# A change to a kernel

A Trainium2 kernel in raw Bass. Each change is traced through the code before it is run; then its result is given, and at the end why.

## The inputs

From the reference program:

~~~python
kernel_name = 'mk_macaron_d1_jaxref_r8_6294f9'
~~~

The reference program's inputs, by name, type and shape:

~~~text
L0_attn_u: float32 [2, 1024, 512]
L0_attn_Lambda_ri: float32 [64, 2]
L0_attn_p_ri: float32 [64, 2]
L0_attn_q_ri: float32 [64, 2]
L0_attn_Vc_ri: float32 [64, 64, 2]
L0_attn_Ct_ri: float32 [1, 64, 2]
L0_attn_Bp: float32 [64, 1]
L0_attn_D: float32 [1]
L0_attn_log_step: float32 [1]
L0_ffn_gate_q: int32 [1376, 512]
L0_ffn_gate_scale: float32 [1376]
L0_ffn_gate_A: float32 [512, 32]
L0_ffn_gate_B: float32 [32, 1376]
L0_ffn_up_q: int32 [1376, 512]
L0_ffn_up_scale: float32 [1376]
L0_ffn_up_A: float32 [512, 32]
L0_ffn_up_B: float32 [32, 1376]
L0_ffn_down_q: int32 [512, 1376]
L0_ffn_down_scale: float32 [512]
L0_ffn_down_A: float32 [1376, 32]
L0_ffn_down_B: float32 [32, 512]
~~~

## The kernel

This version passes the check below. Parts that the changes do not touch are left out, as marked.

~~~python
from contextlib import ExitStack
import concourse.bass as bass
from concourse import mybir
ALU = mybir.AluOpType
ACT = mybir.ActivationFunctionType
F32, F16, I32 = mybir.dt.float32, mybir.dt.float16, mybir.dt.int32
P = 128
Q_ZERO, Q_STEP, LR_SCALE, EPS = 7.5, 0.005, 0.02, 1e-5
Z_SCALE = 2.0 ** 9
A_SCALE = B_SCALE = 2.0 ** 8
P_SCALE = 2.0 ** 4
# ... lines 12 to 17 stand in the diff
    I = gq_d.shape[1]
    R = b_d.shape[0] // 4
    NS = state_d.shape[0]
    KH = H // P
    M = -(-I // P)
    LAST = I - (M - 1) * P
    SUBS = T // P
    TILES = T // 512
    N2 = 2 * TILES
    TS = 4
    L = H
    HH = H // 2
    HALF = HH + 2 * R
# ... lines 31 to 44 left out
    with ExitStack() as ctx:
        def sb(name, shape, dt=F32):
            return ctx.enter_context(nc.sbuf_tensor(name, shape, dt))
        def sem(name):
            return ctx.enter_context(nc.semaphore(name))
# ... lines 50 to 58 left out
        X = sb("X", [P, SUBS, H])
        w = sb("w", [P, 16, I], F16)
        gw, uw = w[:, GATE1:GATE1 + KH, :], w[:, UP1:UP1 + KH, :]
        dw = sb("dw", [P, M, H + 2 * R], F16)
        a_w = sb("a_w", [P, KH, 4 * R], F16)
        gb_w = sb("gb_w", [P, I], F16)
        ub_w = sb("ub_w", [P, I], F16)
        db_w = sb("db_w", [P, H], F16)
        scales = sb("scales", [P, 2, M])
# ... lines 68 to 72 left out
        work = sb("work", [P, 4096])
        ring = sb("ring", [P, 7552])
        PT = sb("PT", [P, 2, 512], F16)
        PdT = sb("PdT", [P, 512], F16)
        p_stack = sb("p_stack", [P, 2, 2, 4, R], F16)
        pd_stack = sb("pd_stack", [P, 2, 4, R], F16)
# ... lines 79 to 82 left out
        minus_half = sb("minus_half", [P, SUBS])
        c_stats = sb("c_stats", [P, 6])
        c_meanvar = sb("c_meanvar", [P, 2])
        c_nmean = sb("c_nmean", [P, SUBS])
        c_bias = sb("c_bias", [P, SUBS])
        c_veps = sb("c_veps", [P, SUBS])
        c_rstd = sb("c_rstd", [P, SUBS])
# ... lines 90 to 110 left out
        def view(flat, start, n, *free, dt=F32):
            size = 1
            for d in free:
                size *= d
            words = size if dt != F16 else size // 2
            piece = flat[0:n, start:start + words]
            if dt != F32:
                piece = piece.bitcast(dt)
            if len(free) > 1:
                dims = "abcd"[:len(free)]
                piece = piece.rearrange(f"p ({' '.join(dims)}) -> p {' '.join(dims)}",
                                        **dict(zip(dims[1:], free[1:])))
            return piece
        xT = view(xT_all, 0, P, 2, 14, HH, dt=F16)
        zs = view(zs_all, 0, P, 7, HH)
        z16 = view(z16_all, 0, P, 2, 2, 7, HH, dt=F16)
        xT_plain = view(xT_all, 0, P, 2, KH, 512, dt=F16)
        zs_plain = view(zs_all, 0, P, 2, H)
        z16_plain = view(z16_all, 0, P, TS, 2, H, dt=F16)
        hT = view(hT_all, 0, P, M, 2, 512, dt=F16)
        t_up = [view(work, 1024 * s, P, 2, HH) for s in range(2)]
        t_gate = [view(work, 1024 * s + 512, P, 2, HH) for s in range(2)]
# ... lines 133 to 139 stand in the diff
        gq_raw = view(ring, 0, P, KH, I, dt=I32)
        up_raw = [view(hT_all, m0 * 512, P, KH, min(m1 * P, I) - m0 * P, dt=I32) for m0, m1 in CHUNKS]
        DQ = 7
        dq_early = [view(ring, KH * I, P, 4, H, dt=I32), view(xT_all, 2048, P, DQ - 4, H, dt=I32)]
        dq_late = view(ring, 0, P, M - DQ, H, dt=I32)
        def dq_raw(m):
            return dq_early[0][:, m, :] if m < 4 else dq_early[1][:, m - 4, :] if m < DQ else dq_late[:, m - DQ, :]
        omega = view(ring, 2048, NS, 3, L)
        den, dsq, res = (view(ring, at, NS, 2, L) for at in (3584, 4608, 5632))
        tab = view(ring, 0, P, 2, KH, L)
        phase, ptmp, toep = view(ring, 4096, P, 2, KH, P), view(ring, 5120, P, 2, P), view(ring, 5376, P, L)
        cz16 = view(ring, 0, P, TS, 2, H, dt=F16)
        czs = view(ring, 2048, P, 2, H)
        czT = view(ring, 3072, P, TS, 2, KH, P, dt=F16) if False else \
            ring[:, 3072:3072 + TS * H].bitcast(F16).rearrange("p (j a k t) -> p j a k t", j=TS, a=2, k=KH)
        toep16, dsum = view(ring, 5888, P, 2, L, dt=F16), view(ring, 6656, P, H)
        s_x = [sem(f"x_sub{j}_loaded") for j in range(TS)]
        s_xrest = [sem(f"x_rest_part{c}_loaded") for c in range(2)]
        s_q = [sem(f"gate_up_chunk{c}_loaded") for c in range(len(CHUNKS))]
        s_dq = [sem(f"down_part{c}_loaded") for c in range(2)]
        s_scale_in = sem("gate_up_scales_loaded")
        s_step_in = sem("log_step_and_d_loaded")
        s_lr = sem("low_rank_a_loaded")
        s_lrb = [sem(f"low_rank_b_{g}_loaded") for g in ("gate", "up")]
        s_lrd = sem("low_rank_down_loaded")
        s_kin = sem("s4_inputs_loaded")
        s_omega = sem("omega_loaded")
        s_tab = sem("tables_loaded")
        s_released = sem("transpose_released")
        s_out = sem("out_stored")
        s_const = sem("constants_ready")
        s_ident = sem("identities_ready")
        s_gcast = sem("gate_cast")
# ... lines 173 to 175 left out
        s_scales = sem("scales_ready")
        s_ahi = sem("low_rank_a_hi_ready")
        s_aw = sem("low_rank_a_ready")
        s_bhi = [sem(f"low_rank_b_{g}_hi_ready") for g in ("gate", "up")]
        s_bw = sem("low_rank_b_ready")
# ... lines 181 to 200 left out
        class Ffn:
            def __init__(self):
# ... lines 203 to 226 left out
                self.dl_mm, self.dsum, self.x_out = s("dl_mm"), s("dsum"), s("x_updated")
# ... lines 228 to 245 left out
        def _(sp):
            for j in range(TS):
                sp.dma_start(X[:, j, :], x_v[:, j, :]).then_inc(s_x[j], 16)
            gq_v = gq_d.rearrange("(k p) i -> p k i", p=P)
            uq_v = uq_d.rearrange("(k p) i -> p k i", p=P)
            for c, (m0, m1) in enumerate(CHUNKS):
# ... lines 252 to 260 stand in the diff
            sp.dma_start(d_scale[:, :], ds_d.partition_broadcast(P)).then_inc(s_lrd, 16)
            for part, (m0, m1) in zip(dq_early, ((0, 4), (4, DQ))):
# ... lines 263 to 268 stand in the diff
                         dq_d[DQ * P:(M - 1) * P, :].rearrange("(m p) h -> p m h", p=P)).then_inc(s_dq[1], 16)
            sp.dma_start(dq_late[0:LAST, M - 1 - DQ, :], dq_d[(M - 1) * P:I, :]).then_inc(s_dq[1], 16)
            sp.dma_start(omega, omega_d.partition_broadcast(NS)).then_inc(s_omega, 16)
            def p_transpose(n, i):
                cols = slice(sub(n, i) * P, sub(n, i) * P + P)
                sp.wait_ge(f.p_stack, n * TS + i + 1)
                if n <= FAST:
                    sp.wait_ge(f.ul_mm, n * M)
                else:
                    sp.wait_ge(f.lr_up, block(n, 0))
                sp.sem_inc(s_released, 1)
                sp.dma_start(PT[:, :, cols], p_stack[:, i % 2, :, :, :].rearrange("p g a r -> p (g a r)"),
                             transpose=True).then_inc(f.PT[i % 2], 16)
            def x_transposes(n):
                for j in range(TS):
                    sp.wait_ge(f.z16, n * TS + j + 1)
                    sp.sem_inc(s_released, 1)
                    sp.dma_start(xT_plain[:, :, :, j * P:(j + 1) * P].rearrange("p a k t -> p (a k) t"),
                                 z16_plain[:, j, :, :].rearrange("p a h -> p (a h)"), transpose=True)\
                        .then_inc(f.xT[j], 16)
            def quarter_transpose(n, j, a):
                q = 2 * (n - FAST) + j
                sp.wait_ge((f.zq_hi, f.zq_lo)[a], (4, 2)[a] * (q + 1))
                sp.sem_inc(s_released, 1)
                sp.dma_start(xT[:, a, :, j * P:(j + 1) * P],
                             z16[:, j, a, :, :].rearrange("p s h -> p (s h)"), transpose=True)\
                    .then_inc(f.xTq[j], 16)
            def conv_transpose(i):
                q, c = i % TS, i // TS
                sp.wait_ge(c_z16, i + 1)
                after(sp, c_mm, i - TS + 1)
                sp.dma_start(czT[:, q, :, :, :].rearrange("p a k t -> p (a k) t"),
                             cz16[:, q, :, :].rearrange("p a h -> p (a h)"), transpose=True)\
                    .then_inc(c_zT[q], 16)
            def stores(n):
                for j in range(TS):
                    s = (n - TILES) * TS + j
                    sp.wait_ge(f.x_out, SUBS + s + 1)
                    sp.dma_start(out_v[:, s:s + 1, :], X[:, s:s + 1, :]).then_inc(s_out, 16)
            for n in range(N2):
# ... lines 309 to 312 left out
                if n + 1 < FAST:
                    sp.wait_ge(f.u_mm, (n + 1) * M)
                    x_transposes(n + 1)
                elif n + 1 < N2:
                    if n < FAST:
                        sp.wait_ge(f.u_mm, (n + 1) * M)
                    else:
                        sp.wait_ge(f.p7, block(n + 1, 0))
# ... lines 321 to 328 left out
                if n + 1 < N2:
                    for i in range(TS):
                        p_transpose(n + 1, i)
                if n == 0:
                    sp.wait_ge(s_res, 2)
                    sp.dma_start(tab, tab_d.rearrange("c (k p) m -> p c k m", p=P)).then_inc(s_tab, 16)
# ... lines 335 to 337 left out
            sp.wait_ge(s_out, 16 * SUBS)
        @block_.gpsimd
        def _(pool):
# ... lines 341 to 355 left out
            def cast_gate(c):
                cols = slice(CHUNKS[c][0] * P, min(CHUNKS[c][1] * P, I))
                pool.wait_ge(s_q[c], 32)
                pool.tensor_scalar(gw[:, :, cols], gq_raw[:, :, cols], -Q_ZERO, 1.0, ALU.add, ALU.mult)\
                    .then_inc(s_gcast, 1)
# ... lines 361 to 365 left out
            def s4_norms():
# ... lines 367 to 375 left out
                link(pool.tensor_tensor(den[:, 0, :], den[:, 0, :], dsq[:, 0, :], ALU.add))
                link(pool.tensor_tensor(den[:, 0, :], den[:, 0, :], dsq[:, 1, :], ALU.add))
                pool.tensor_scalar(den[:, 1, :], omega[:, 2, :], a_step[:, 2:3], None, ALU.mult)
                link(pool.tensor_scalar(dsq[:, 1, :], omega[:, 1, :], nlam[:, 1:2], None, ALU.mult))
                link(pool.tensor_tensor(den[:, 1, :], den[:, 1, :], dsq[:, 1, :], ALU.add))
                pool.tensor_tensor(dsq[:, 0, :], den[:, 0, :], den[:, 0, :], ALU.mult)
                link(pool.tensor_tensor(dsq[:, 1, :], den[:, 1, :], den[:, 1, :], ALU.mult))
                pool.tensor_tensor(dsq[:, 0, :], dsq[:, 0, :], dsq[:, 1, :], ALU.add).then_inc(s_den, 1)
# ... lines 384 to 387 left out
            def conv_rstds(c):
                subs = slice(c * TS, (c + 1) * TS)
# ... lines 390 to 400 left out
            def h_split(n, m):
                b, r = m % 2, rows[m]
                pool.wait_ge(f.h[b], uses(n, m) + 1)
                pool.tensor_scalar(hT[0:r, m, 0, :], h32[0:r, b, :], 1.0, 0.0, ALU.mult, ALU.add)\
# ... lines 405 to 408 left out
            def z_low(n, j, half):
                q, ops = 2 * (n - FAST) + j, (slice(0, 4), slice(4, 7))[half]
                pool.wait_ge(f.zq_hi, 4 * q + 3 + half)
                pool.tensor_tensor(z16[:, j, 1, ops, :], zs[:, ops, :], z16[:, j, 0, ops, :], ALU.subtract)\
                    .then_inc(f.zq_lo, 1)
            ln_rstd(0, 0, 1, 2)
            pool.wait_ge(s_ahi, 2)
# ... lines 416 to 425 stand in the diff
                    ln_rstd(1, 0, 1)
                if m in (0, DQ):
                    pool.wait_ge(s_dq[m // DQ], 32)
                pool.tensor_scalar(dw[0:rows[m], m, 0:H], dq_raw(m)[0:rows[m], :], -Q_ZERO, 1.0,
                                   ALU.add, ALU.mult).then_inc(s_dcast, 1)
            ln_rstd(1, 2, 3)
# ... lines 432 to 467 left out
        def _(act):
            act.dma_start(step_in[:, :], step_d.partition_broadcast(P)).then_inc(s_step_in, 16)
            act.dma_start(a_raw, a_d.rearrange("(k p) r -> p k r", p=P)).then_inc(s_lr, 16)
            act.dma_start(scales[:, :, :], scales_d).then_inc(s_scale_in, 16)
            act.wait_ge(s_step_in, 16)
            nc.scalar.activation(a_step[:, 0:1], step_in[0:NS, 0:1], ACT.Exp, scale=-1.0).then_inc(s_exp, 1)
            nc.scalar.activation(first_silu[:, :], step_in[0:NS, 0:1], ACT.Silu)
            def p_high(n, i):
                act.wait_ge(f.p_mm, n * TS + i + 1)
                if n * TS + i < TS + 2:
                    after(act, f.p_t0, n * TS + i - 1)
                else:
                    act.wait_ge(f.PT[i % 2], (n - 1) * 32 + i // 2 * 16)
                for slot, part in ((0, 0), (3, 0), (2, 1)):
                    last = nc.scalar.activation(
                        p_stack[:, i % 2, :, slot, :],
                        p_bank(n, i)[:, part * 2 * R:(part + 1) * 2 * R].rearrange("p (g r) -> p g r", g=2),
                        ACT.Copy, scale=P_SCALE / (Z_SCALE * A_SCALE))
                last.then_inc(f.p_hi, 1)
            def p_out(j):
                act.wait_ge(f.p_t0, j + 1)
                nc.scalar.activation(PT[:, :, j * P:(j + 1) * P],
                                     bank[7][:, 0:P].bitcast(F16).rearrange("p (a t) -> p a t", a=2),
                                     ACT.Copy).then_inc(f.PT0, 1)
            def pd_high(n, j):
# ... lines 493 to 495 left out
                for slot, col in ((0, 0), (3, 0), (2, R)):
                    last = nc.scalar.activation(pd_stack[:, j % 2, slot, :], acc(j)[:, 1, HH + col:HH + col + R],
                                                ACT.Copy, scale=1.0 / (H_SCALE * A_SCALE))
                last.then_inc(f.pd_hi, 1)
            def pd_copy(n, j):
                act.wait_ge(f.pd_t, n * TS + j + 1)
                after(act, f.dl_mm, n * TS + j)
                nc.scalar.activation(PdT[:, j * P:(j + 1) * P], aux_banks(n)[0][:, 0:P // 2].bitcast(F16), ACT.Copy)\
                    .then_inc(f.pd_out, 1)
            def x_out(j, k, bank_t):
                act.wait_ge(f.tp0, k + 1)
                nc.scalar.activation(xT_plain[:, :, :, j * P:(j + 1) * P],
                                     bank[bank_t][:, :].bitcast(F16).rearrange("p (a k t) -> p a k t", a=2, k=KH),
                                     ACT.Copy).then_inc(f.xT0[j], 1)
            def scaled(accum, g, m):
                return nc.scalar.activation(accum, accum, ACT.Copy, scale=scales[0:rows[m], g, m:m + 1])
            def h_high(n, m):
                b, r = m % 2, rows[m]
                act.wait_ge(f.h[b], uses(n, m) + 1)
                nc.scalar.activation(hT[0:r, m, 0, :], h32[0:r, b, :], ACT.Copy).then_inc(f.hhi[b], 1)
            def gate_silu(n, m):
# ... lines 517 to 519 left out
                nc.scalar.activation(silu[0:r, b, :], gate_bank[b][0:r, :], ACT.Silu, scale=LR_OUT)\
                    .then_inc(f.silu[b], 1)
            def sum_silu(n, m):
# ... lines 523 to 525 left out
                nc.scalar.activation(silu[0:r, b, :].rearrange("p (c t) -> p c t", c=2), gate_sums(m), ACT.Silu,
                                     scale=LR_OUT).then_inc(f.silu[b], 1)
            def z_high(n, j, i):
                q, k = 2 * (n - FAST) + j, n * TS + 2 * j + 2
                ops = (slice(1, 3), slice(3, 5), slice(0, 1), slice(5, 7))[i]
# ... lines 531 to 541 left out
                nc.scalar.activation(z16[:, j, 0, ops, :], zs[:, ops, :], ACT.Copy).then_inc(f.zq_hi, 1)
            def conv_norm(i):
                act.wait_ge(c_nb, i // TS + 1)
                after(act, c_z16, i - 1)
                nc.scalar.activation(czs[:, i % 2, :], X[:, i, :], ACT.Identity, bias=c_bias[:, i:i + 1],
                                     scale=c_rstd[:, i:i + 1]).then_inc(c_zs, 1)
            def conv_high(i):
# ... lines 549 to 551 left out
                nc.scalar.activation(cz16[:, q, 0, :], czs[:, i % 2, :], ACT.Copy).then_inc(c_zhi, 1)
            def plain_blocks(n):
                for m in range(M):
                    b, r = m % 2, rows[m]
                    act.wait_ge(f.g_mm, n * M + m + 1)
                    scaled(gate_bank[b][0:r, :], 0, m).then_inc(f.tg[b], 1)
                    if m:
                        gate_silu(n, m - 1)
                    act.wait_ge(f.u_mm, n * M + m + 1)
# ... lines 561 to 567 stand in the diff
            def fast_blocks(n, c):
                for m in range(M):
                    s, r, k = m % 2, rows[m], block(n, m)
                    sums = bank[4 * s + 3][0:r, 0:HH]
                    act.wait_ge(f.p1, k + 1)
                    after(act, f.up_s, k - 1)
                    if m == 1:
                        act.wait_ge(f.x_out, n * TS)
                    nc.scalar.activation(t_up[s][0:r, 0, :], sums, ACT.Copy, scale=scales[0:r, 1, m:m + 1])\
# ... lines 577 to 579 left out
                    nc.scalar.activation(t_gate[s][0:r, 1, :], bank[4 * s + 1][0:r, 0:HH], ACT.Copy,
                                         scale=scales[0:r, 0, m:m + 1]).then_inc(f.t5, 1)
                    act.wait_ge(f.p6, k + 1)
                    nc.scalar.activation(t_up[s][0:r, 1, :], sums, ACT.Copy, scale=scales[0:r, 1, m:m + 1])\
# ... lines 584 to 593 left out
                    nc.scalar.activation(t_gate[s][0:r, 0, :], sums, ACT.Copy, scale=scales[0:r, 0, m:m + 1])\
                        .then_inc(f.t21, 1)
            def tile(n):
# ... lines 597 to 615 left out
                if more:
                    p_high(n + 1, 0)
                if s4:
                    act.wait_ge(s_toep, 1)
                    nc.scalar.activation(toep[:, :], bank[0][:, :], ACT.Copy).then_inc(s_tcopy, 1)
                if more:
                    p_high(n + 1, 1)
# ... lines 623 to 625 left out
                if more:
                    p_high(n + 1, 2)
                pd_high(n, 3)
                if more:
                    p_high(n + 1, 3)
                pd_copy(n, 3)
            def z_first_high(j):
                act.wait_ge(f.zs, j + 1)
                nc.scalar.activation(z16_plain[:, j, 0, :], zs_plain[:, j % 2, :], ACT.Copy).then_inc(f.zhi, 1)
            def low_rank_a_high():
                act.wait_ge(s_lr, 16)
                nc.scalar.activation(a_w[:, :, 0:2 * R], a_raw, ACT.Copy, scale=A_SCALE).then_inc(s_ahi, 1)
                nc.scalar.activation(a_raw, a_raw, ACT.Copy, scale=A_SCALE).then_inc(s_ahi, 1)
            def cast_up(c):
                act.wait_ge(s_q[c], 32)
# ... lines 641 to 663 stand in the diff
        def _(dve):
            V = nc.vector
            def ln_stats(n, *order):
                for i in order:
                    k, s = n * TS + i, (n * TS + sub(n, i)) % SUBS
                    if n >= TILES:
                        dve.wait_ge(c_out, s + 1)
                    V.bn_stats(stats[:, :], X[:, s, :])
# ... lines 672 to 674 left out
                    V.tensor_scalar(veps[:, i, :], meanvar[:, i, 1:2], EPS, 1.0 / Z_SCALE ** 2,
                                    ALU.add, ALU.mult).then_inc(f.var, 1)
            def ln_scale(n, j):
                b, k = j % 2, n * TS + j
                after(dve, f.z16, k - 1)
                dve.wait_ge(f.rstd, k + 1)
                V.tensor_scalar(zs_plain[:, b, :], X[:, k % SUBS, :], meanvar[:, j, 0:1], rstd[:, j, :],
                                ALU.subtract, ALU.mult).then_inc(f.zs, 1)
            def ln_high(n, j):
                dve.wait_ge(f.zs, n * TS + j + 1)
                if n == 1:
                    dve.wait_ge(f.tp0, j + 1)
                V.tensor_copy(z16_plain[:, j, 0, :], zs_plain[:, j % 2, :]).then_inc(f.zhi, 1)
# ... lines 688 to 691 left out
            def ln_apply(n, j):
                ln_scale(n, j)
                ln_high(n, j)
                ln_low(n, j)
            def x_out(j, k, bank_t):
                dve.wait_ge(f.tp0, k + 1)
                V.tensor_copy(xT_plain[:, :, :, j * P:(j + 1) * P],
                              bank[bank_t][:, :].bitcast(F16).rearrange("p (a k t) -> p a k t", a=2, k=KH))\
                    .then_inc(f.xT0[j], 1)
            def z_apply(n, j):
                q = 2 * (n - FAST) + j
                after(dve, f.zq_lo, 2 * q)
                for i, ops in ((2 * j, slice(B11, B21 + 1)), (2 * j + 1, slice(0, 2))):
                    k, s = n * TS + i, (n * TS + sub(n, i)) % SUBS
                    dve.wait_ge(f.rstd, k + 1)
                    V.tensor_scalar(zs[:, ops, :], X[:, s, :].rearrange("p (c h) -> p c h", c=2),
# ... lines 708 to 731 left out
            def p_split(n, i):
                dve.wait_ge(f.p_hi, n * TS + i + 1)
                V.scalar_tensor_tensor(p_stack[:, i % 2, :, 1, :],
                                       p_bank(n, i)[:, 0:2 * R].rearrange("p (g r) -> p g r", g=2),
                                       P_SCALE / (Z_SCALE * A_SCALE), p_stack[:, i % 2, :, 0, :],
                                       ALU.mult, ALU.subtract).then_inc(f.p_stack, 1)
            def pd_split(n, j):
                dve.wait_ge(f.pd_hi, n * TS + j + 1)
                V.scalar_tensor_tensor(pd_stack[:, j % 2, 1, :], acc(j)[:, 1, HH:HH + R],
                                       1.0 / (H_SCALE * A_SCALE), pd_stack[:, j % 2, 0, :],
                                       ALU.mult, ALU.subtract).then_inc(f.pd_stack, 1)
            def h_product(n, m, up):
# ... lines 744 to 747 left out
                V.scalar_tensor_tensor(shape(h32[0:r, b, :]), up, H_SCALE * LR_OUT, shape(silu[0:r, b, :]),
# ... lines 749 to 754 left out
            def up_scaled(n, m):
# ... lines 756 to 758 left out
                V.scalar_tensor_tensor(up_sums(m), up_sums(m), scales[0:r, 1, m:m + 1], t_up[s][0:r, :, :],
                                       ALU.mult, ALU.add).then_inc(f.up_s, 1)
            def gate_scaled(n, m):
                s, r, k = m % 2, rows[m], block(n, m)
                dve.wait_ge(f.t21, k + 1)
                V.scalar_tensor_tensor(gate_sums(m), gate_sums(m), scales[0:r, 0, m:m + 1], t_gate[s][0:r, :, :],
                                       ALU.mult, ALU.add).then_inc(f.gate_s, 1)
# ... lines 766 to 772 left out
            def down_add(n, j):
                b, k = j % 2, n * TS + j
                s = k % SUBS
                dve.wait_ge(f.dl_mm, k + 1)
                after(dve, f.x_out, k)
                dve.wait_ge(f.d_read[b], n * 2 + j // 2 + 1)
                V.scalar_tensor_tensor(dsum[:, :], aux_banks(n)[1][:, :], 0.5 * LR_SCALE / B_SCALE,
                                       dtmp[:, b, :], ALU.mult, ALU.add).then_inc(f.dsum, 1)
                dve.wait_ge(f.dsum, k + 1)
                V.tensor_tensor(X[:, s, :], X[:, s, :], dsum[:, :], ALU.add).then_inc(f.x_out, 1)
                if n < TILES and j < 3:
                    conv_stats(n, j)
            def conv_stats(n, j):
                s = n * TS + j
                dve.wait_ge(f.x_out, s + 1)
                V.bn_stats(c_stats[:, :], X[:, s, :])
# ... lines 789 to 792 left out
                V.tensor_scalar(c_veps[:, s:s + 1], c_meanvar[:, 1:2], EPS, 1.0 / Z_SCALE ** 2,
                                ALU.add, ALU.mult).then_inc(c_var, 1)
# ... lines 795 to 839 left out
            def tile(n):
# ... lines 841 to 877 left out
                if s4:
                    s4_split()
                if more:
                    p_split(n + 1, 3)
                down_read(n, 3)
                down_add(n, 3)
# ... lines 884 to 893 stand in the diff
                last = slice(3 * R, 4 * R)
                V.tensor_scalar(d_scale[:, :], d_scale[:, :], 0.5 * Q_STEP / H_SCALE, None, ALU.mult)
                V.tensor_scalar(db_w[:, :], db_raw, B_SCALE, None, ALU.mult).then_inc(s_dhi, 1)
                dve.wait_ge(s_dhi, 1)
                V.scalar_tensor_tensor(db_w[last, :], db_raw[last, :], B_SCALE, db_w[last, :],
                                       ALU.mult, ALU.subtract)
            def down_a():
                V.tensor_scalar(dw[:, :, H:H + R], da_raw, A_SCALE, None, ALU.mult).then_inc(s_dhi, 1)
                dve.wait_ge(s_dhi, 2)
                V.scalar_tensor_tensor(dw[:, :, H + R:H + 2 * R], da_raw, A_SCALE, dw[:, :, H:H + R],
# ... lines 904 to 912 left out
            def s4_vectors():
# ... lines 914 to 916 left out
                for i in range(2):
# ... lines 918 to 920 left out
                    V.scalar_tensor_tensor(w1[:, 2 * i:2 * i + 2], rr[:, 0, :], lr, vt[:, 0, :],
                                           ALU.mult, ALU.add)
# ... lines 923 to 926 left out
            def s4_inverse(half):
                dve.wait_ge(s_den, 1)
                cols = slice(half * L // 2, (half + 1) * L // 2)
                V.reciprocal(dsq[:, 1, cols], dsq[:, 0, cols]).then_inc(s_inverse, 1)
            def weight_sum(i, *halves):
                out, a, b, op = ((S1, GATE1, GATE2, ALU.add), (S3, UP1, GATE1, ALU.subtract),
                                 (S2, S1, UP1, ALU.subtract), (S4, UP2, S2, ALU.subtract))[i]
                for k in halves:
                    if i == 0 and k == 0:
                        dve.wait_ge(s_gcast, len(CHUNKS))
                        dve.wait_ge(s_ucast, len(CHUNKS))
                    after(dve, s_wsum, (0, 0, 2, 6)[i])
                    V.tensor_tensor(w[:, out + k, :], w[:, a + k, :], w[:, b + k, :], op).then_inc(s_wsum, 1)
            def product(o, ar, ai, br, bi):
                V.tensor_tensor(cw[:, 12, :], ar, br, ALU.mult)
                V.tensor_tensor(cw[:, 13, :], ai, bi, ALU.mult)
                V.tensor_tensor(cw[:, 14, :], ar, bi, ALU.mult)
                link(V.tensor_tensor(cw[:, 15, :], ai, br, ALU.mult))
                V.tensor_tensor(cw[:, o, :], cw[:, 12, :], cw[:, 13, :], ALU.subtract)
                link(V.tensor_tensor(cw[:, o + 1, :], cw[:, 14, :], cw[:, 15, :], ALU.add))
            def s4_sums(part):
                if part == 0:
                    dve.wait_ge(s_cauchy, 1)
                    link(V.tensor_copy(cs[:, :, :], bank[5][:, 0:8 * KH].rearrange("p (k c) -> p k c", c=8)))
                    product(0, cs[:, :, 1], cs[:, :, 5], cs[:, :, 2], cs[:, :, 6])
                elif part == 1:
                    product(2, opk[:, 0, :], opk[:, 1, :], cw[:, 0, :], cw[:, 1, :])
                else:
                    product(4, opk[:, 0, :], opk[:, 1, :], cs[:, :, 3], cs[:, :, 7])
                    link(V.tensor_scalar(cw[:, 4, :], cw[:, 4, :], 1.0, None, ALU.add))
            def s4_roots(part):
                if part == 0:
                    V.tensor_tensor(cw[:, 6, :], cw[:, 4, :], cw[:, 4, :], ALU.mult)
                    link(V.tensor_tensor(cw[:, 7, :], cw[:, 5, :], cw[:, 5, :], ALU.mult))
                    link(V.tensor_tensor(cw[:, 6, :], cw[:, 6, :], cw[:, 7, :], ALU.add))
# ... lines 962 to 965 left out
                else:
                    product(10, cw[:, 2, :], cw[:, 3, :], cw[:, 8, :], cw[:, 9, :])
                    V.tensor_tensor(cw[:, 0, :], cs[:, :, 0], cw[:, 10, :], ALU.subtract)
                    link(V.tensor_tensor(cw[:, 1, :], cs[:, :, 4], cw[:, 11, :], ALU.subtract))
                    link(V.tensor_scalar(cw[:, 2:4, :], cw[:, 0:2, :], 2.0 / (L * Z_SCALE), None, ALU.mult))
            def s4_phase(k):
# ... lines 972 to 976 left out
                V.scalar_tensor_tensor(phase[:, 0, k, :], cos, at_r, ptmp[:, 0, :], ALU.mult, ALU.add)
                link(V.scalar_tensor_tensor(phase[:, 1, k, :], sin, at_r, ptmp[:, 1, :],
                                            ALU.mult, ALU.subtract))
                if k == KH - 1:
                    V.tensor_scalar(d_col[:, :], step_in[:, 1:2], 1.0 / Z_SCALE, None, ALU.mult)\
                        .then_inc(s_phase, 1)
            def s4_diagonal():
# ... lines 984 to 986 left out
                V.scalar_tensor_tensor(toep[:, 0:P], ident[:, :], d_col[:, :], toep[:, 0:P],
                                       ALU.mult, ALU.add).then_inc(s_masked, 1)
            def s4_maximum():
                dve.wait_ge(s_masked, 2)
                V.tensor_reduce(k_max[:, :], toep[0:1, :], mybir.AxisListType.X, ALU.max,
# ... lines 992 to 1002 left out
            def conv_add(i):
                dve.wait_ge(c_mm, i + 1)
                V.scalar_tensor_tensor(X[:, i, :], c_bank[i % TS][:, :], k_scale[:, 0:1], X[:, i, :],
                                       ALU.mult, ALU.add).then_inc(c_out, 1)
            def x_stats(j):
                dve.wait_ge(s_x[j], 16)
                ln_stats(0, j)
            x_stats(0)
            x_stats(1)
            ln_scale(0, 0)
            x_stats(2)
# ... lines 1014 to 1036 stand in the diff
        def _(pe):
            mm = nc.tensor.matmul
            def x_transpose(j, k, bank_t):
                pe.wait_ge(f.z16, k + 1)
                if k >= 2:
                    pe.wait_ge(f.xT0[k - 2], 1)
                dst = bank[bank_t][:, :].bitcast(F16).rearrange("p (a k t) -> p a k t", a=2, k=KH)
                for a in range(2):
                    for c in range(KH):
                        last = nc.tensor.transpose(dst[:, a, c, :], z16_plain[:, j, a, c * P:(c + 1) * P],
                                                   ident16[:, :])
                last.then_inc(f.tp0, 1)
            def p_product(n, i):
                s = sub(n, i)
                if n == 0:
                    pe.wait_ge(f.xT0[i], 1)
                elif n < FAST:
                    pe.wait_ge(f.xT[i], n * 16)
                else:
                    pe.wait_ge(f.xTq[i // 2], (n - FAST + 1) * 32)
                if not (n == 0 and i < 3):
                    pe.wait_ge(f.p_stack, i - 2 if n == 0 else n * TS + i)
                if n < FAST:
                    terms = [(xT_plain[:, a, c, s * P:(s + 1) * P], c) for c in range(KH) for a in range(2)]
                else:
                    j = s % 2
                    ops = ((B11, 0), (B21, 2)) if s < 2 else ((T1, 0), (B11, 0), (B22, 2))
                    terms = [(xT[:, a, 2 * op + k, j * P:(j + 1) * P], c + k)
                             for op, c in ops for k in range(2) for a in range(2)]
                for t, (x, c) in enumerate(terms):
                    last = mm(p_bank(n, i)[:, 0:4 * R], x, a_w[:, c, :], start=(t == 0), stop=(t == len(terms) - 1))
                last.then_inc(f.p_mm, 1)
            def p_transpose(j):
                pe.wait_ge(f.p_stack, j + 1)
                after(pe, f.PT0, j)
                for g in range(2):
                    last = nc.tensor.transpose(bank[7][:, g * P // 2:(g + 1) * P // 2].bitcast(F16),
                                               p_stack[:, j % 2, g, :, :].rearrange("p a r -> p (a r)"), ident16[:, :])
                last.then_inc(f.p_t0, 1)
            def h_ready(n, m):
                if m == 0:
                    for last in (M - 4, M - 5):
                        pe.wait_ge(f.hlo[last % 2], uses(n, last) + 1)
                if m >= M - 3:
                    pe.wait_ge(f.hlo[m % 2], uses(n, m) + 1)
            def down_pass(n, j, c, blocks):
                width, src = (HALF, HH)[c], (slice(HH, H + 2 * R), slice(0, HH))[c]
# ... lines 1084 to 1089 left out
                for m in blocks:
# ... lines 1091 to 1094 left out
                    for a in range(2):
                        last = mm(acc(j)[:, 1 - c, 0:width], hT[0:rows[m], m, a, j * P:(j + 1) * P],
                                  dw[0:rows[m], m, src], start=(m == 0 and a == 0),
                                  stop=(m == M - 1 and a == 1))
                if blocks[-1] == M - 1:
                    last.then_inc((f.pd_mm, f.d_mm[j % 2])[c], 1)
# ... lines 1101 to 1111 left out
                mm(aux_banks(n)[1][:, :], PdT[:, j * P:(j + 1) * P], db_w[:, :], start=True, stop=True)\
                    .then_inc(f.dl_mm, 1)
            def low_rank(n, g, m):
                b, r, cols = m % 2, rows[m], slice(m * P, m * P + rows[m])
                if m == 0 and g == 0:
                    if n == 0:
                        pe.wait_ge(f.PT0, TS)
# ... lines 1119 to 1126 stand in the diff
                    pe.wait_ge((f.tg, f.tu)[g][b], uses(n, m) + 1)
                    mm(dst[0:r, :], wb[:, cols], PT[:, g, :], start=False, stop=True,
                       skip_group_check=True).then_inc(done, 1)
                else:
                    sums, ready, done = ((gate_sums(m), f.gate_s, f.lr_gate), (up_sums(m), f.up_s, f.lr_up))[g]
                    pe.wait_ge(ready, block(n, m) + 1)
                    for c in range(2):
                        last = mm(sums[:, c, :], wb[:, cols], PT[:, g, c * HH:(c + 1) * HH], start=False, stop=True,
                                  skip_group_check=True)
                    last.then_inc(done, 1)
            def product(n, g, m):
                b, r, cols = m % 2, rows[m], slice(m * P, m * P + rows[m])
                wg, dst, done = ((gw, gate_bank[b], f.g_mm), (uw, up_bank[b], f.u_mm))[g]
                after(pe, (f.silu, f.h)[g][b], uses(n, m))
                if m == 0 and g == 1:
                    pe.wait_ge(f.p_stack, n * TS + TS)
                if m == 0 and g == 0 and n:
                    pe.wait_ge(s_bread, 1)
                if m == 1 and g == 0:
                    after(pe, f.dsum, n * TS)
                if n == 0:
                    pe.wait_ge((s_gcast, s_ucast)[g], 1 + sum(m >= m1 for _, m1 in CHUNKS))
                for c in range(KH):
                    for a in range(2):
                        last = mm(dst[0:r, :], wg[:, c, cols], xT_plain[:, a, c, :],
# ... lines 1152 to 1161 stand in the diff
                        cauchy(n)
            def part(m, dst, blocks, op, first, ks=(0, 1)):
                r, cols = rows[m], slice(m * P, m * P + rows[m])
                for k in ks:
                    for a in range(2):
                        last = mm(dst[0:r, 0:HH], w[:, blocks + k, cols], xT[:, a, 2 * op + k, :],
                                  start=(first and k == 0 and a == 0), stop=(k == 1 and a == 1),
                                  skip_group_check=True)
                return last
            def fast_blocks(n):
                c = conv_group(n - 1)
                for m in range(M):
# ... lines 1174 to 1189 left out
                    part(m, gate_2, UP1, B11, True).then_inc(f.p1, 1)
                    part(m, gate_1, GATE2, T4, True)
                    pe.wait_ge(f.h[s], uses(n, m))
                    part(m, up_2, S1, T1, True).then_inc(f.p5, 1)
                    pe.wait_ge(f.t11, k + 1)
                    part(m, gate_2, S2, T2, False).then_inc(f.p6, 1)
                    if m == 0:
                        pe.wait_ge(f.dsum, n * TS)
                    part(m, up_1, UP2, B21, True, (0,))
                    if m:
                        low_rank(n, 0, m - 1)
                    part(m, up_1, UP2, B21, False, (1,))
                    if m:
                        low_rank(n, 1, m - 1)
                    pe.wait_ge(f.t5, k + 1)
                    part(m, up_2, S4, B22, False).then_inc(f.p3, 1)
                    pe.wait_ge(f.t12, k + 1)
                    part(m, gate_2, S3, T3, False).then_inc(f.p7, 1)
            def tile(n):
# ... lines 1209 to 1214 left out
                for g in range(2):
                    low_rank(n, g, M - 1)
# ... lines 1217 to 1222 left out
                if more:
                    p_product(n + 1, 0)
                pd_transpose(n, 0)
                down_pass(n, 1, 1, LATE)
                if n == 0:
                    pe.wait_ge(s_kin, 32)
                    for v in range(2):
                        last = mm(bank[0][0:NS, v:v + 1], vct[:, v, :], bp, start=True, stop=True)
                    last.then_inc(s_bmm, 1)
# ... lines 1232 to 1237 left out
                if more:
                    p_product(n + 1, 1)
# ... lines 1240 to 1253 left out
                if more:
                    p_product(n + 1, 2)
# ... lines 1256 to 1258 left out
                if more:
                    p_product(n + 1, 3)
# ... lines 1261 to 1263 left out
            def cauchy(n):
# ... lines 1265 to 1267 left out
                for k in range(KH):
                    cols = slice(8 * k, 8 * k + 8)
                    mm(bank[5][:, cols], res[:, 0, k * P:(k + 1) * P], w1[:, :], start=True, stop=False)
                    last = mm(bank[5][:, cols], res[:, 1, k * P:(k + 1) * P], w2[:, :], start=False, stop=True)
                last.then_inc(s_cauchy, 1)
            def toeplitz():
                pe.wait_ge(s_phase, 1)
                for k in range(KH):
                    for c in range(2):
                        last = mm(bank[0][:, :], phase[:, c, k, :], tab[:, c, k, :],
                                  start=(k == 0 and c == 0), stop=(k == KH - 1 and c == 1))
                last.then_inc(s_toep, 1)
# ... lines 1280 to 1283 left out
            def conv_product(i):
# ... lines 1285 to 1288 left out
                for k in range(KH):
                    for a, t in (0, 0), (1, 0), (0, 1):
                        last = mm(c_bank[q][:, k * P:L], czT[:, q, a, k, :], toep16[:, t, 0:L - k * P],
                                  start=(k == 0 and a == 0 and t == 0), stop=(k == KH - 1 and t == 1))
                last.then_inc(c_mm, 1)
            pe.wait_ge(s_ident, 2)
            def warm(count):
                for _ in range(count):
                    mm(bank[7][:, P:2 * P], ident16[:, :], ident16[:, :], start=True, stop=True)
            def first_products(j):
                pe.wait_ge(f.xT0[j], 1)
                cols = slice(j * P, (j + 1) * P)
                for g, wg in enumerate((gw, uw)):
                    pe.wait_ge((s_gcast, s_ucast)[g], 1)
                    for c in range(KH):
                        for a in range(2):
                            last = mm(bank[g][:, cols], wg[:, c, 0:P], xT_plain[:, a, c, cols],
                                      start=(j == 0 and c == 0 and a == 0), stop=(c == KH - 1 and a == 1),
# ... lines 1307 to 1331 stand in the diff
def kernel(**inputs):
    import numpy as _np
    import concourse.bacc as _bacc
    from concourse import mybir as _mybir
    from concourse.bass_utils import run_bass_kernel_spmd as _run
    a = {k: _np.asarray(v) for k, v in inputs.items()}
    H = a["L0_attn_u"].shape[-1]
    I = a["L0_ffn_gate_q"].shape[0]
    M = -(-I // P)
    def columns(v):
        padded = _np.zeros(M * P, v.dtype)
        padded[:I] = v
        return padded.reshape(M, P).T
    down_a = _np.zeros((M * P, a["L0_ffn_down_A"].shape[1]), a["L0_ffn_down_A"].dtype)
    down_a[:I] = a["L0_ffn_down_A"]
# ... lines 1347 to 1356 left out
    data = [
# ... lines 1358 to 1361 left out
        ("scales", _np.stack([columns(a["L0_ffn_gate_scale"]), columns(a["L0_ffn_up_scale"])], axis=1)),
# ... lines 1363 to 1380 left out
~~~

## The check

Each version is built for the chip and then run in the instruction-level simulator with its race detector on. The run must end, and the outputs must be finite and agree with the reference within bounds. A version can fail by a data race, a semaphore race, a deadlock, NaN or inf, wrong values, a read of memory that it has not written, or a refusal by the build. The simulator fills memory that was never written with NaN and refuses most reads of bytes that still belong to an earlier tile.

## Change 1, to the kernel above

~~~diff
--- before.py
+++ after.py
@@ -12,6 +12,7 @@
 H_SCALE = 2.0 ** 2
 LR_OUT = LR_SCALE / (P_SCALE * B_SCALE)
 CHUNKS = [(0, 2), (2, 5), (5, 8), (8, 11)]
+B_FIRST = 2 * P
 def s4_macaron(nc, x_d, state_d, step_d, gq_d, uq_d, dq_d, scales_d, ds_d, a_d, b_d, da_d, db_d,
                omega_d, opk_d, tab_d, out_d):
     T, H = x_d.shape
@@ -133,7 +134,8 @@
         dtmp = view(work, 1024, P, 2, H)
         silu = view(work, 2048, P, 2, 512)
         h32 = view(work, 3072, P, 2, 512)
-        b_raw = view(work, 0, P, 2, I)
+        b_raw = X[:, 2 * TS:SUBS, :].rearrange("p s h -> p (s h)")[:, 0:2 * I].rearrange("p (g i) -> p g i", g=2)
+        b_parts = (slice(0, B_FIRST), slice(B_FIRST, I))
         a_raw = view(z16_all, 2048, P, KH, 2 * R)
         da_raw = view(z16_all, 2304, P, M, R)
         db_raw = view(z16_all, 2656, P, H)
@@ -252,9 +254,9 @@
                 cols = slice(m0 * P, min(m1 * P, I))
                 sp.dma_start(gq_raw[:, :, cols], gq_v[:, :, cols]).then_inc(s_q[c], 16)
                 sp.dma_start(up_raw[c], uq_v[:, :, cols]).then_inc(s_q[c], 16)
-                if c == 0:
+                if c < 2:
                     for g in range(2):
-                        sp.dma_start(b_raw[:, g, :], b_d[:, g, :]).then_inc(s_lrb[g], 16)
+                        sp.dma_start(b_raw[:, g, b_parts[c]], b_d[:, g, b_parts[c]]).then_inc(s_lrb[g], 16)
             sp.dma_start(X[:, TS:2 * TS, :], x_v[:, TS:2 * TS, :]).then_inc(s_xrest[0], 16)
             sp.dma_start(da_raw, da_d).then_inc(s_lrd, 16)
             sp.dma_start(db_raw, db_d).then_inc(s_lrd, 16)
@@ -263,6 +265,7 @@
                 sp.dma_start(part, dq_d[m0 * P:m1 * P, :].rearrange("(m p) h -> p m h", p=P)).then_inc(s_dq[0], 16)
             sp.dma_start(state[:, :], state_d).then_inc(s_kin, 16)
             sp.dma_start(opk[:, :, :], opk_d).then_inc(s_kin, 16)
+            sp.wait_ge(s_bw, 4)
             sp.dma_start(X[:, 2 * TS:SUBS, :], x_v[:, 2 * TS:SUBS, :]).then_inc(s_xrest[1], 16)
             sp.wait_ge(s_gcast, len(CHUNKS))
             sp.dma_start(dq_late[:, 0:M - 1 - DQ, :],
@@ -416,10 +419,12 @@
             pool.tensor_tensor(a_w[:, :, 2 * R:4 * R], a_raw, a_w[:, :, 0:2 * R], ALU.subtract).then_inc(s_aw, 1)
             ln_rstd(0, 3)
             cast_gate(0)
+            cast_gate(1)
             for g, wb in enumerate((gb_w, ub_w)):
-                pool.wait_ge(s_lrb[g], 16)
-                pool.tensor_scalar(wb[:, :], b_raw[:, g, :], B_SCALE, 0.0, ALU.mult, ALU.add).then_inc(s_bhi[g], 1)
-            for c in range(1, len(CHUNKS)):
+                pool.wait_ge(s_lrb[g], 32)
+                pool.tensor_scalar(wb[:, b_parts[1]], b_raw[:, g, b_parts[1]], B_SCALE, 0.0, ALU.mult, ALU.add)\
+                    .then_inc(s_bhi[g], 1)
+            for c in range(2, len(CHUNKS)):
                 cast_gate(c)
             for m in range(M):
                 if m == DQ:
@@ -561,7 +566,10 @@
                     scaled(up_bank[b][0:r, :], 1, m).then_inc(f.tu[b], 1)
                     if m:
                         h_high(n, m - 1)
-                    if n == 0 and m in (0, 2, 4):
+                    if n == 0 and m == 0:
+                        p_out(2)
+                        p_out(3)
+                    if n == 0 and m in (2, 4):
                         cast_up(1 + m // 2)
                     if n + 1 == FAST and 3 <= m <= 6:
                         z_high(n + 1, 0, m - 3)
@@ -641,23 +649,28 @@
                 cols = slice(CHUNKS[c][0] * P, min(CHUNKS[c][1] * P, I))
                 nc.scalar.activation(uw[:, :, cols], up_raw[c], ACT.Copy, bias=-Q_ZERO)\
                     .then_inc(s_ucast, 1)
+            def low_rank_b_high(g):
+                wb, cols = (gb_w, ub_w)[g], b_parts[0]
+                act.wait_ge(s_lrb[g], 16)
+                nc.scalar.activation(wb[:, cols], b_raw[:, g, cols], ACT.Copy, scale=B_SCALE).then_inc(s_bhi[g], 1)
             z_first_high(0)
             low_rank_a_high()
             z_first_high(1)
             x_out(0, 0, 2)
             cast_up(0)
-            x_out(1, 1, 3)
+            z_first_high(2)
             p_high(0, 0)
+            z_first_high(3)
+            p_high(0, 1)
+            low_rank_b_high(0)
+            low_rank_b_high(1)
             x_out(2, 2, 2)
-            p_high(0, 1)
             p_high(0, 2)
             p_out(0)
+            cast_up(1)
+            p_high(0, 3)
             p_out(1)
-            p_high(0, 3)
-            p_out(2)
-            p_out(3)
             act.wait_ge(s_scales, 1)
-            act.wait_ge(s_bw, 2)
             for n in range(N2):
                 tile(n)
         @block_.vector
@@ -884,10 +897,10 @@
                 if n == 0:
                     s4_inverse(0)
                     s4_inverse(1)
-            def low_rank_b(g):
-                wb, last = (gb_w, ub_w)[g], slice(3 * R, 4 * R)
-                dve.wait_ge(s_bhi[g], 1)
-                V.scalar_tensor_tensor(wb[last, :], b_raw[last, g, :], B_SCALE, wb[last, :],
+            def low_rank_b(part, g):
+                wb, last, cols = (gb_w, ub_w)[g], slice(3 * R, 4 * R), b_parts[part]
+                dve.wait_ge(s_bhi[g], part + 1)
+                V.scalar_tensor_tensor(wb[last, cols], b_raw[last, g, cols], B_SCALE, wb[last, cols],
                                        ALU.mult, ALU.subtract).then_inc(s_bw, 1)
             def down_b():
                 dve.wait_ge(s_lrd, 48)
@@ -1014,23 +1027,24 @@
             ln_low(0, 0)
             ln_scale(0, 1)
             x_stats(3)
-            dve.wait_ge(s_scale_in, 16)
-            V.tensor_scalar(scales[:, :, :], scales[:, :, :], Q_STEP / (Z_SCALE * LR_OUT), None, ALU.mult)\
-                .then_inc(s_scales, 1)
             ln_low(0, 1)
             ln_scale(0, 2)
-            ln_high(0, 2)
+            x_out(1, 1, 3)
+            ln_scale(0, 3)
             ln_low(0, 2)
-            ln_scale(0, 3)
-            ln_high(0, 3)
             ln_low(0, 3)
             p_split(0, 0)
             x_out(3, 3, 3)
             p_split(0, 1)
+            dve.wait_ge(s_scale_in, 16)
+            V.tensor_scalar(scales[:, :, :], scales[:, :, :], Q_STEP / (Z_SCALE * LR_OUT), None, ALU.mult)\
+                .then_inc(s_scales, 1)
             p_split(0, 2)
-            low_rank_b(0)
+            low_rank_b(0, 0)
+            low_rank_b(0, 1)
             p_split(0, 3)
-            low_rank_b(1)
+            low_rank_b(1, 0)
+            low_rank_b(1, 1)
             for n in range(N2):
                 tile(n)
         @block_.tensor
@@ -1119,8 +1133,8 @@
                     else:
                         for b_pt in range(2):
                             pe.wait_ge(f.PT[b_pt], n * 32)
-                if n == 0 and m == 0:
-                    pe.wait_ge(s_bw, g + 1)
+                if n == 0 and m in (0, B_FIRST // P):
+                    pe.wait_ge(s_bw, (1 if m == 0 else 3) + g)
                 wb = (gb_w, ub_w)[g]
                 if n < FAST:
                     dst, done = ((gate_bank[b], f.gl_mm), (up_bank[b], f.ul_mm))[g]
@@ -1152,10 +1166,15 @@
                                   start=(c == 0 and a == 0), stop=(c == KH - 1 and a == 1))
                 last.then_inc(done, 1)
             def plain_blocks(n):
-                for m in range(M):
+                if n == 0:
+                    product(n, 0, 1)
+                    p_transpose(3)
+                    product(n, 1, 1)
                     for g in range(2):
-                        if n or m:
-                            product(n, g, m)
+                        low_rank(n, g, 0)
+                for m in range(0 if n else 2, M):
+                    for g in range(2):
+                        product(n, g, m)
                         if m:
                             low_rank(n, g, m - 1)
                     if n == 1 and m == 1:
@@ -1307,25 +1326,24 @@
                                       skip_group_check=True)
                     if j == TS - 1:
                         last.then_inc((f.g_mm, f.u_mm)[g], 1)
-            warm(60)
+            warm(96)
             x_transpose(0, 0, 2)
-            warm(12)
+            warm(28)
             x_transpose(1, 1, 3)
             pe.wait_ge(s_aw, 1)
             p_product(0, 0)
+            p_product(0, 1)
             first_products(0)
             x_transpose(2, 2, 2)
-            p_product(0, 1)
+            first_products(1)
             x_transpose(3, 3, 3)
-            first_products(1)
             p_product(0, 2)
             p_transpose(0)
-            p_transpose(1)
             first_products(2)
             p_product(0, 3)
+            p_transpose(1)
             first_products(3)
             p_transpose(2)
-            p_transpose(3)
             for n in range(N2):
                 tile(n)
 _OUT = ((2, 1024, 512), "float32")
~~~

### Trace

1. Hunks in order.
 - `B_FIRST = 2 * P` = 256.
 - `b_raw` moves from `work` to `X[:, 8:SUBS, :]`; `b_parts` = columns 0–255 and 256–I.
 - SP: two B loads per g, at c = 0 and c = 1, both on `s_lrb[g]`.
 - SP: `wait_ge(s_bw, 4)` before the load of `X[:, 2 * TS:SUBS, :]`.
 - Pool: `cast_gate(1)` earlier; scales only part 1 of `gb_w`/`ub_w`, after `s_lrb[g]` 32, incrementing `s_bhi[g]`.
 - ACT: `p_out(2)`, `p_out(3)` move into block 0; `cast_up(1)` moves to the prologue; new `low_rank_b_high` writes part 0, incrementing `s_bhi[g]`; prologue reordered.
 - DVE: `low_rank_b(part, g)`; prologue reordered; `scales` later.
 - PE: `s_bw` waits at m = 0 and 2; block 1 products come before `low_rank` 0; prologue reordered.

2. Does the new `b_raw` fit? The output is (2, 1024, 512), so H = 512. CHUNKS end at block 11, so M = 11 and I is at most 1408, making 2I at most 2816 words. Rows 8 and up of X need six subs for that. SUBS is `T // P`, with T from a left-out shape, so SUBS cannot be read directly from a printed number. Nothing printed contradicts the fit.

3. Who else touches those rows of X early? `x_stats(0..3)` and `ln_scale(0, j)` read subs 0–3, and the `s_xrest[0]` load writes subs 4–7. The load of subs 8 and up now follows `sp.wait_ge(s_bw, 4)`. The four increments come from `low_rank_b` calls, the last two of which wait `s_bhi[g]` 2, so both ACT and Pool have finished reading `b_raw`. The overwrite is therefore ordered after all readers.

4. Does that SP wait deadlock? The fourth `s_bw` follows `p_split(0, 3)`, which needs `p_high(0, 3)`, which needs `cast_up(1)` (`s_q[1]` 32) and `p_product(0, 3)`. The chunk loads, B loads, scales and A loads all precede the wait or stand on the ACT queue. `p_product(0, 3)` follows `first_products(2)`, needing `s_gcast` 1 and `s_ucast` 1: chunk 0 only. No term in this chain needs the loads behind the wait.

5. Prologue cycles. DVE `x_out(1, 1, 3)` waits `tp0` 2; the second transpose waits `z16` 2 (from `ln_low(0, 1)`, earlier on DVE) and goes to bank 3. `ln_scale(0, 3)` needs `z16` 2, already produced. ACT `z_first_high(3)` waits `zs` 4, which DVE issues before `ln_low(0, 2)`. `p_high(0, 2)` needs `p_t0` 1, supplied by `p_transpose(0)`, which needs `p_stack` 1. `p_high(0, 3)` needs `p_t0` 2: `p_transpose(1)` follows `p_product(0, 3)` on PE and needs `PT0` 1, which is `p_out(0)`, earlier on ACT. `p_transpose(2)` needs `PT0` 2, `p_out(1)`. No cycle.

6. Block 0. PE runs `product(0, 0, 1)`, then `p_transpose(3)` needing `PT0` 3. ACT gives that through `p_out(2)` after `g_mm` 1 and `u_mm` 1, both posted by `first_products(3)`, which precedes. `p_out(3)` then waits `p_t0` 4. `low_rank(0, 0, 0)` waits `PT0` 4. `product(0, g, 1)` needs cast count 1 + (1 >= 2) = 1. This closes.

7. Do the `s_bw` numbers match? DVE order is (part 0, g 0), (0, 1), (1, 0), (1, 1), giving 1, 2, 3, 4. PE waits 1 and 2 at m = 0, 3 and 4 at m = 2; blocks 0 and 1 use columns 0–255. All four increments come from DVE, so the counts name the right part.

8. Is `s_lrb[g]` 16 still a statement about part 0? SP issues the part-0 load at c = 0 and the part-1 load at c = 1, with no wait between them, each `.then_inc(s_lrb[g], 16)`. ACT waits `act.wait_ge(s_lrb[g], 16)` and reads `b_raw[:, g, cols]` for columns 0–255. The Trainium skill's DMA page states that completion is not FIFO per issuing engine and that two DMAs in flight on one semaphore can fill each other's count. For example, 12 engine increments of part 0 plus 4 of part 1 reach 16 while part 0 is incomplete. Different increments can meet this wait. Pool's 32 is the full total and is sound; ACT's 16 is not. No other line of ACT before it depends on the part-0 B load: `cast_up(0)` waits `s_q[0]`, a different pair of loads. The suspicion stands.

9. Is `s_bhi[g]` 1 tied to ACT? Two engines now increment it: ACT, `low_rank_b_high(g)`, after part 0; Pool, after part 1. DVE runs `low_rank_b(0, g)`, waits `s_bhi[g]` 1 and reads `wb[last, 0:256]`, which ACT writes. Pool reaches its increment after `cast_gate(1)` and `s_lrb[g]` 32; neither depends on `low_rank_b_high`. ACT reaches its own after `p_high(0, 1)`, which hangs on PE and DVE. Nothing orders Pool's increment after ACT's or after DVE's wait. If Pool posts first, count 1 is met with columns 0–255 of `wb` unwritten, and DVE both reads and rewrites them beside ACT's write. That is likely a second ambiguous wait of the same kind. DVE's wait at 2 is the total and is sound.

10. New operand legality. `low_rank_b_high` reads F32 SBUF and writes F16 SBUF with an immediate scale, and the DVE slice starts at partition 3R for all inputs and output, as before. Moved `scales` on DVE still precedes ACT's `wait_ge(s_scales, 1)` consumer. `z_first_high(2)`, `(3)` replace `ln_high`, with `zhi` now all from ACT in order 1 to 4. These close.

11. Weighing. Space, deadlock and the `s_bw` counts close. The wait on `s_lrb[g]` at 16 on ACT, and likely the one on `s_bhi[g]` at 1 on DVE, can be satisfied by increments from the wrong producer, independently of the schedule the run happens to take. A data race on `wb` or `b_raw` follows only from the wrong increment arriving first, so the ambiguous semaphore wait is the earlier and certain fault. The forecast is a semaphore race, with the ACT wait on `s_lrb[0]` met first.

Verdict before the run: it fails with a semaphore race (chance of passing: 4 in 100).

### Result

The version failed with a semaphore race.

~~~text
SemaphoreRace: Activation (I-894) waits for semaphore $115 low_rank_b_gate_loaded >= 16, which can be met by SP (I-58) (incremented it to 16) and also by SP (I-62) (incremented it to 32): on hardware the wait may pass after either.
~~~

## Trying a fix

Step 8 found it: Activation's wait for 16 on low_rank_b_gate_loaded ($115, s_lrb[0]) can be met by either of SP's loads, I-58 or I-62. Step 9's s_bhi[g] at 1 is the same slip. Each part gets its own semaphore in both lists.

~~~diff
--- before.py
+++ after.py
@@ -163,5 +163,5 @@
         s_step_in = sem("log_step_and_d_loaded")
         s_lr = sem("low_rank_a_loaded")
-        s_lrb = [sem(f"low_rank_b_{g}_loaded") for g in ("gate", "up")]
+        s_lrb = [sem(f"low_rank_b_{g}_part{c}_loaded") for c in range(2) for g in ("gate", "up")]
         s_lrd = sem("low_rank_down_loaded")
         s_kin = sem("s4_inputs_loaded")
@@ -179,5 +179,5 @@
         s_ahi = sem("low_rank_a_hi_ready")
         s_aw = sem("low_rank_a_ready")
-        s_bhi = [sem(f"low_rank_b_{g}_hi_ready") for g in ("gate", "up")]
+        s_bhi = [sem(f"low_rank_b_{g}_hi_part{c}_ready") for c in range(2) for g in ("gate", "up")]
         s_bw = sem("low_rank_b_ready")
         s_dhi = sem("low_rank_down_hi_ready")
@@ -257,5 +257,5 @@
                 if c < 2:
                     for g in range(2):
-                        sp.dma_start(b_raw[:, g, b_parts[c]], b_d[:, g, b_parts[c]]).then_inc(s_lrb[g], 16)
+                        sp.dma_start(b_raw[:, g, b_parts[c]], b_d[:, g, b_parts[c]]).then_inc(s_lrb[2 * c + g], 16)
             sp.dma_start(X[:, TS:2 * TS, :], x_v[:, TS:2 * TS, :]).then_inc(s_xrest[0], 16)
             sp.dma_start(da_raw, da_d).then_inc(s_lrd, 16)
@@ -422,7 +422,7 @@
             cast_gate(1)
             for g, wb in enumerate((gb_w, ub_w)):
-                pool.wait_ge(s_lrb[g], 32)
+                pool.wait_ge(s_lrb[2 + g], 16)
                 pool.tensor_scalar(wb[:, b_parts[1]], b_raw[:, g, b_parts[1]], B_SCALE, 0.0, ALU.mult, ALU.add)\
-                    .then_inc(s_bhi[g], 1)
+                    .then_inc(s_bhi[2 + g], 1)
             for c in range(2, len(CHUNKS)):
                 cast_gate(c)
@@ -900,5 +900,5 @@
             def low_rank_b(part, g):
                 wb, last, cols = (gb_w, ub_w)[g], slice(3 * R, 4 * R), b_parts[part]
-                dve.wait_ge(s_bhi[g], part + 1)
+                dve.wait_ge(s_bhi[2 * part + g], 1)
                 V.scalar_tensor_tensor(wb[last, cols], b_raw[last, g, cols], B_SCALE, wb[last, cols],
                                        ALU.mult, ALU.subtract).then_inc(s_bw, 1)
~~~

Every s_lrb entry now has one load and every s_bhi entry one producer, so each wait has a single possible cause. DVE waits on ACT for part 0 and on Pool for part 1, so s_bw at 4 still follows every read of b_raw. Four more semaphores are taken; 256 exist. A fault in a left-out line or in the reordered prologue could still show, but the printed waits close, so a pass is likely. Chance of passing: 84 in 100.

The patched version passed the check.

The pass confirms the patch as a whole; it was not run on a chip. The split of `s_lrb` cures the fault, gives up no overlap and keeps the change. The cause's "is the same slip" is too strong for `s_bhi`: ACT's two increments have landed before DVE's first wait on it, so no data is read early. Pool's increment is still ordered after neither ACT's increment nor DVE's wait. The split of `s_bhi` was not needed for that wait; it adds two semaphores and no order.

## Why change 1 failed

A wait below the full count of two loads in flight on one semaphore proves neither load. The rule is in the Trainium skill's DMA page: completion is not FIFO per issuing engine, and two such DMAs can fill each other's count. Before the change each `s_lrb[g]` had one load, so 16 was its full total.

`s_bhi[g]` is a different case. Its part-0 increment from ACT is already ordered before DVE's wait through `f.p_hi`: `low_rank_b_high(0)` and `low_rank_b_high(1)` stand before `p_high(0, 2)` on ACT, and DVE runs `p_split(0, 2)` before `low_rank_b(0, 0)`. DVE cannot read columns 0–255 of `wb` early, whenever Pool's increment arrives. The wait for 1 is not ambiguous either: ACT's increment has already met it, so Pool's increment is harmless, although it is ordered neither after DVE's wait nor after ACT's increment.

By the skill page a chip could be harmed by the fault in `s_lrb`: ACT could read columns 0–255 of `b_raw` before all of part 0 had landed. Not run on a chip.

The trace in hindsight. The forecast of a semaphore race on ACT's wait on `s_lrb[0]` was right, and step 8 decided it.

Step 9 is right that nothing orders Pool's increment after ACT's or after DVE's wait, but it is false that DVE then "both reads and rewrites them beside ACT's write". DVE runs `p_split(0, 2)` first, which waits for `f.p_hi` 3, posted by `p_high(0, 2)`. On ACT, a strict FIFO, that follows both calls of `low_rank_b_high`, so ACT's own increment is in before DVE waits. The second wait is therefore neither ambiguous nor "of the same kind" as the one on `s_lrb[g]`, where data can be read early.

Step 11 repeats the false part where it has a data race on `wb` follow from the order in which the increments arrive; only `b_raw` is exposed, through the ACT wait on `s_lrb[g]`. The message names only the wait on `s_lrb[0]`, and the patched version splits both lists.

Step 2 rests on the unprinted value of T; step 5 rests partly on the left-out `ln_low` and `after`.

To carry over. When one DMA load is split in two on a shared semaphore, check every wait below the combined total, since either half can fill it. For a compute semaphore with two producers, ask whether earlier waits on the consumer already prove the increments that the wait needs, and, if they do not, whether the increment that the wait does not count is ordered after the wait or after the increments that it counts.
